# A change to a kernel

A Trainium2 kernel in Tile. Each change is traced through the code before it is run; then its result is given, and at the end why.

## The inputs

From the reference program:

~~~python
kernel_name = 'mk_adaln_d2_jaxref_r8_197e6f'
~~~

The reference program's inputs, by name, type and shape:

~~~text
L0_attn_x: float32 [16, 256, 128]
L0_attn_Wqkv: float32 [128, 384]
L0_attn_bqkv: float32 [384]
L0_attn_Wout: float32 [128, 128]
L0_attn_bout: float32 [128]
L0_attn_rel_emb: float32 [511, 8]
L0_ffn_router_w: float32 [128, 16]
L0_ffn_router_b: float32 [16]
L0_ffn_gate_up_proj: float32 [16, 128, 256]
L0_ffn_gate_up_bias: float32 [16, 256]
L0_ffn_down_proj: float32 [16, 128, 128]
L0_ffn_down_bias: float32 [16, 128]
L0_c: float32 [16, 128]
L0_wmod: float32 [128, 768]
L1_attn_Wk: float32 [128, 1024]
L1_attn_Wv: float32 [128, 1024]
L1_attn_Wo: float32 [1024, 128]
L1_attn_gate: float32 [16, 2]
L1_attn_freqs: float32 [16, 64]
L1_ffn_W_r: float32 [128, 128]
L1_ffn_W_k: float32 [128, 128]
L1_ffn_W_v: float32 [128, 128]
L1_ffn_mu_r: float32 [128]
L1_ffn_mu_k: float32 [128]
L1_c: float32 [16, 128]
L1_wmod: float32 [128, 768]
~~~

## The kernel

This version passes the check below.

~~~python
import math
from contextlib import ExitStack
import concourse.bass as bass
import concourse.tile as tile
from concourse import mybir
from concourse.bass import ts
from concourse.masks import make_identity
from concourse._compat import with_exitstack
F32 = mybir.dt.float32
AF = mybir.ActivationFunctionType
ALU = mybir.AluOpType
AX = mybir.AxisListType
ENG = mybir.EngineType
IN_ORDER = {ENG.PE, ENG.DVE, ENG.Activation, ENG.Pool}
P = 128
B, T, D = 16, 256, 128
NIT = T // P
NCH = B // 2
EPS = 1e-5
NH, DH = 16, 8
NU, NS = 2, 2
NR = NU * NS
ONES = 16
QSCALE = 1.0 / math.sqrt(DH)
ROUTED = (2, 7)
NE, TOPK = 16, 4
ALPHA, LIMIT = 1.702, 7.0
GONE = -3.0e38
HD = 1024
NJ = HD // P
PHASE = 10.0
ROUND = 12582912.0
TWO_PI = 2.0 * math.pi
TWO_PI_IN = 6.283185
PI_IN = 3.1415925
TWO_PI_HI = 6.28125
TWO_PI_LO = TWO_PI - TWO_PI_HI
@with_exitstack
def tile_adaln_two_layers(ctx: ExitStack, tc: tile.TileContext, a: dict, out: bass.AP):
    nc = tc.nc
    const = ctx.enter_context(tc.tile_pool(name="const", bufs=1))
    small = ctx.enter_context(tc.tile_pool(name="small", bufs=4))
    def load(name, shape, src):
        t = const.tile(shape, F32, tag=name, name=name)
        nc.sync.dma_start(t, src)
        return t
    ident = const.tile([P, P], F32, tag="ident", name="ident")
    make_identity(nc, ident)
    neg_half4 = const.tile([P, 4], F32, tag="neg_half4", name="neg_half4")
    nc.gpsimd.memset(neg_half4, -0.5)
    neg_half = neg_half4[:, 0:NIT]
    neg_one = const.tile([P, 4], F32, tag="neg_one", name="neg_one")
    nc.gpsimd.memset(neg_one, -1.0)
    half_pi = const.tile([P, 1], F32, tag="half_pi", name="half_pi")
    ramp = const.tile([P, NE], F32, tag="ramp", name="ramp")
    inv_sqrt_t = const.tile([P, NIT], F32, tag="inv_sqrt_t", name="inv_sqrt_t")
    def later_constants():
        nc.gpsimd.memset(half_pi, math.pi / 2)
        nc.gpsimd.iota(ramp, [[-1, NE]], base=NE, channel_multiplier=0, allow_small_or_imprecise_dtypes=True)
        nc.gpsimd.iota(inv_sqrt_t, [[P, NIT]], base=1, channel_multiplier=1, allow_small_or_imprecise_dtypes=True)
        nc.gpsimd.tensor_tensor(inv_sqrt_t, inv_sqrt_t, neg_half, ALU.pow)
    setup_pool = tc.tile_pool(name="setup", bufs=1, side="right")
    setup = setup_pool.__enter__()
    cT0 = setup.tile([P, B], F32, tag="cT0", name="cT0")
    nc.sync.dma_start(cT0, a["c0T"])
    wmod0 = setup.tile([P, 6 * D], F32, tag="wmod0", name="wmod0")
    nc.sync.dma_start(wmod0, a["wmod0"])
    x = []
    for b in range(B):
        t = const.tile([P, NIT, D], F32, tag=f"x{b}", name=f"x{b}")
        x.append(t)
    def load_x(b, queue=nc.sync):
        queue.dma_start(x[b], a["x"][b].rearrange("(i p) d -> p i d", p=P))
    load_x(0, nc.scalar)
    load_x(1, nc.scalar)
    wq = load("wq", [P, NU, P], a["wq"])
    wk = load("wk", [P, NU, P], a["wk"])
    wv = load("wv", [P, P], a["wv"])
    bq = load("bq", [P, NR], a["bq"])
    of_head = load("of_head", [P, NS], a["of_head"])
    bk = load("bk", [P, NU], a["bk"])
    rel = load("rel", [P, T], a["rel"])
    bv_col = load("bv_col", [P, 1], a["bv"])
    wout = load("wout", [P, D], a["wout"])
    bout_bc = load("bout_bc", [P, D], a["bout"].partition_broadcast(P))
    wr = load("wr", [P, NE], a["router_w"])
    br_bc = load("br_bc", [P, NE], a["router_b"].partition_broadcast(P))
    for b in range(2, B):
        load_x(b)
    freqs = load("freqs", [P, NJ], a["freqs"])
    gates = const.tile([P, NJ, 2], F32, tag="gates", name="gates")
    by_parity = a["gate"].rearrange("(j two) c -> two j c", two=2)
    for i in range(2):
        nc.sync.dma_start(gates[i * 64 : (i + 1) * 64], by_parity[i].partition_broadcast(64))
    wr_now = load("wr_now", [P, D], a["WrT"])
    wk_now = load("wk_now", [P, D], a["WkT"])
    w_v = load("w_v", [P, D], a["WvT"])
    mu_r = load("mu_r", [P, 1], a["mu_r"])
    mu_k = load("mu_k", [P, 1], a["mu_k"])
    def gated(dst, src, pool, tag):
        shape = list(dst.shape)
        sign = pool.tile(shape, F32, tag=f"{tag}_sign", name=f"{tag}_sign")
        nc.vector.tensor_scalar(sign, src, 0.0, 2.0, ALU.is_ge, ALU.mult)
        size = pool.tile(shape, F32, tag=f"{tag}_size", name=f"{tag}_size")
        nc.vector.scalar_tensor_tensor(size, sign, 1.0, src, ALU.subtract, ALU.mult)
        nc.vector.tensor_scalar(size, size, 0.25, None, ALU.max)
        nc.vector.scalar_tensor_tensor(dst, sign, 1.0, size, ALU.subtract, ALU.mult)
    mod = [const.tile([P, 6, B], F32, tag=f"mod{n}", name=f"mod{n}") for n in range(2)]
    gbT0, gaT1, gbT1 = (const.tile([P, B], F32, tag=nm, name=nm) for nm in ("gbT0", "gaT1", "gbT1"))
    ga0 = const.tile([P, B, D], F32, tag="ga0", name="ga0")
    def silu(n, c, pool):
        sig = pool.tile([P, B], F32, tag=f"silu_sig{n}", name=f"silu_sig{n}")
        nc.scalar.activation(sig, c, AF.Sigmoid)
        sc = pool.tile([P, B], F32, tag=f"silu{n}", name=f"silu{n}")
        nc.vector.tensor_mul(sc, c, sig)
        return sc
    def modulation(n, wmod, sc, ks, psum):
        pm = psum.tile([P, len(ks), B], F32, tag="m", name=f"pmod{n}_{ks[0]}")
        for i, k in enumerate(ks):
            nc.tensor.matmul(pm[:, i, :], wmod[:, ts(k, D)], sc, start=True, stop=True)
        nc.vector.tensor_copy(mod[n][:, ks[0] : ks[-1] + 1, :], pm)
        for k in (1, 4):
            if k in ks:
                nc.vector.tensor_scalar(mod[n][:, k, :], mod[n][:, k, :], 1.0, None, ALU.add)
    def figures(c, tag):
        stats = small.tile([P, 4, nc.vector.BN_STATS_DIM], F32, tag="stats", name=f"stats_{tag}_{c}")
        mv = small.tile([P, 4, nc.vector.BN_AGGR_DIM], F32, tag="mv", name=f"mv_{tag}_{c}")
        for i in range(4):
            nc.vector.bn_stats(stats[:, i, :], x[2 * c + i // 2][:, i % 2, :])
            nc.vector.bn_aggr(mv[:, i, :], stats[:, i, :])
        return mv
    def normalizer(c, mv, pool, tag):
        rstd = pool.tile([P, 4], F32, tag=f"rstd_{tag}", name=f"rstd_{tag}_{c}")
        nc.gpsimd.tensor_scalar(rstd, mv[:, :, 1], EPS, None, ALU.add)
        nc.gpsimd.tensor_tensor(rstd, rstd, neg_half4, ALU.pow)
        off = pool.tile([P, 4], F32, tag=f"mean_{tag}", name=f"mean_{tag}_{c}")
        nc.gpsimd.tensor_tensor(off, mv[:, :, 0], neg_one, ALU.mult)
        nc.gpsimd.tensor_tensor(off, off, rstd, ALU.mult)
        return rstd, off
    def normed(c, scale_off, pool, tag, place="hn3"):
        rstd, off = scale_off
        hn = pool.tile([P, 4, D], F32, tag=place, name=f"hn_{tag}_{c}")
        for i in range(4):
            nc.scalar.activation(
                hn[:, i, :],
                x[2 * c + i // 2][:, i % 2, :],
                AF.Identity,
                bias=off[:, i : i + 1],
                scale=rstd[:, i : i + 1],
            )
        return hn
    def turned(c, hn, psum, tag):
        pt = psum.tile([P, 4, P], F32, tag="m", name=f"pln_{tag}_{c}")
        for i in range(4):
            nc.tensor.transpose(pt[:, i, :], hn[:, i, :], ident)
        return pt
    def modulated(c, pt, shift, scale, dsts):
        for k in range(2):
            b = 2 * c + k
            nc.scalar.activation(
                dsts[k],
                pt[:, 2 * k : 2 * k + 2, :].rearrange("p i t -> p (i t)"),
                AF.Identity,
                bias=mod[1][:, shift, b : b + 1],
                scale=mod[1][:, scale, b : b + 1],
            )
    with ExitStack() as moe_scope:
        moe_in = moe_scope.enter_context(tc.tile_pool(name="moe_in", bufs=1))
        hT2 = [moe_in.tile([P, 2, T], F32, tag=f"hT2_{c}", name=f"hT2_{c}") for c in range(NCH)]
        def load_moe(name, shape, src):
            t = moe_in.tile(shape, F32, tag=name, name=name)
            nc.sync.dma_start(t, src)
            return t
        w_gu = load_moe("w_gu", [P, NE, 2 * D], a["gate_up"].rearrange("e h f -> h e f"))
        b_gu = load_moe("b_gu", [P, 2, NE], a["gate_up_b"])
        w_dn = load_moe("w_dn", [P, NE, D], a["down"].rearrange("e i h -> i e h"))
        b_dn = load_moe("b_dn", [NE, D], a["down_b"])
        logits = moe_in.tile([P, 4 * NCH, NE], F32, tag="logits", name="logits")
        scores_of = moe_in.tile([P, 4 * NCH, NE], F32, tag="scores", name="scores")
        score = [scores_of[:, 4 * c : 4 * c + 4, :] for c in range(NCH)]
        logit = [logits[:, 4 * c : 4 * c + 4, :] for c in range(NCH)]
        def route(c, rt):
            m = 4 * (c - ROUTED[ROUTED.index(c) - 1] if c != ROUTED[0] else c + 1)
            lg = logits[:, 4 * c + 4 - m : 4 * c + 4, :]
            shape = [P, m, NE]
            def tl(nm):
                return rt.tile([P, m, NE], F32, tag=f"rt_{nm}", name=f"rt_{nm}_{c}")
            def tl1(nm, k=0):
                return rt.tile([P, m], F32, tag=f"rt_{nm}", name=f"rt_{nm}_{c}_{k}")
            def wide(t):
                return t.unsqueeze(2).to_broadcast(shape)
            left, top = lg, None
            for k in range(TOPK):
                yield "late"
                most = tl1(f"most{min(k, 1)}", k)
                nc.vector.tensor_reduce(most, left, AX.X, ALU.max)
                top = top if k else most
                at = tl("at")
                nc.vector.tensor_tensor(at, left, wide(most), ALU.is_equal)
                nc.vector.tensor_tensor(at, at, ramp.unsqueeze(1).to_broadcast(shape), ALU.mult)
                yield "late"
                first = tl1("first", k)
                nc.vector.tensor_reduce(first, at, AX.X, ALU.max)
                nc.vector.tensor_tensor(at, at, wide(first), ALU.is_equal)
                yield "late"
                rest = tl("left")
                nc.vector.scalar_tensor_tensor(rest, at, GONE, left, ALU.mult, ALU.add)
                left = rest
            yield "late"
            chosen = tl("chosen")
            nc.vector.tensor_tensor(chosen, left, lg, ALU.not_equal)
            e = tl("exp")
            nc.vector.tensor_tensor(e, lg, wide(top), ALU.subtract)
            nc.scalar.activation(e, e, AF.Exp)
            nc.vector.tensor_tensor(e, e, chosen, ALU.mult)
            yield "late"
            total = tl1("total")
            nc.vector.tensor_reduce(total, e, AX.X, ALU.add)
            nc.vector.reciprocal(total, total)
            nc.vector.tensor_tensor(scores_of[:, 4 * c + 4 - m : 4 * c + 4, :], e, wide(total), ALU.mult)
        cross = moe_scope.enter_context(tc.tile_pool(name="cross", bufs=2))
        wide_pool = moe_scope.enter_context(tc.tile_pool(name="wide", bufs=3))
        dram = moe_scope.enter_context(tc.tile_pool(name="moe_dram", bufs=2, space=bass.MemoryType.DRAM))
        SOME = 4
        scTs, rows_, wide = {}, {}, {}
        def spread_scores(c, psum):
            psc = psum.tile([NE, 4, P], F32, tag="m", name=f"psc_{c}")
            for i in range(4):
                nc.tensor.transpose(psc[:, i, :], score[c][:, i, :], ident)
            scTs[c] = cross.tile([NE, 2 * T], F32, tag="scT", name=f"scT_{c}")
            nc.scalar.activation(scTs[c], psc.rearrange("e i t -> e (i t)"), AF.Copy, scale=1.0 / ALPHA)
            rows_[c] = dram.tile([NE, 2 * T], F32, tag="rows", name=f"scores_{c}")
            nc.sync.dma_start(rows_[c], scTs[c])
        def widened(q):
            c, h = divmod(q, NE // SOME)
            wide[q] = wide_pool.tile([P, SOME, 2 * T], F32, tag="wide", name=f"wide_{q}")
            nc.sync.dma_start(wide[q], rows_[c][h * SOME : (h + 1) * SOME, :].partition_broadcast(P))
        with ExitStack() as scope:
            ap = scope.enter_context(tc.tile_pool(name="attn", bufs=2))
            ap1 = scope.enter_context(tc.tile_pool(name="attn1", bufs=1))
            rt = scope.enter_context(tc.tile_pool(name="route", bufs=2))
            p_m = scope.enter_context(tc.tile_pool(name="pa_m", bufs=8, space=bass.MemoryType.PSUM))
            scope.enter_context(tc.manual_schedule(engines=IN_ORDER))
            home = {"psum": p_m}
            def bank(shape, nm):
                return home["psum"].tile(shape, F32, tag="m", name=nm)
            v_aug = [ap1.tile([P, 4, NH, 32], F32, tag=f"v_aug{i}", name=f"v_aug{i}") for i in range(2)]
            maxima = [ap1.tile([P, NIT, P], F32, tag=f"maxima{i}", name=f"maxima{i}") for i in range(3)]
            ga_bias = cross.tile([P, B, D], F32, tag="ga_bias", name="ga_bias", bufs=1)
            def filled(i):
                nc.gpsimd.memset(v_aug[i], 0.0)
                nc.gpsimd.memset(v_aug[i][:, :, :, DH : DH + 1], 1.0)
            sc0 = silu(0, cT0, setup)
            def rest_of_setup():
                modulation(0, wmod0, sc0, (3, 4, 5), p_m)
                pg = bank([B, D], "pgate")
                nc.tensor.matmul(pg, sc0, wmod0[:, ts(2, D)], start=True, stop=True)
                rows = setup.tile([B, D], F32, tag="rows", name="rows")
                gated(rows, pg, setup, "rows")
                there = dram.tile([B, D], F32, tag="ga_rows", name="ga_rows", bufs=1)
                nc.sync.dma_start(there, rows)
                nc.sync.dma_start(ga0, there.partition_broadcast(P))
                pb = bank([P, D], "pbias")
                nc.tensor.matmul(pb, bv_col.to_broadcast([P, P]), wout, start=True, stop=True)
                bias = ap1.tile([P, D], F32, tag="bias", name="bias")
                nc.vector.tensor_tensor(bias, pb, bout_bc, ALU.add)
                yield "late"
                gated(gbT0, mod[0][:, 5, :], setup, "gb0")
                for i in range(5):
                    yield "late"
                nc.gpsimd.tensor_scalar(b_dn, b_dn, ALPHA, None, ALU.mult)
                for q in range(4):
                    yield "late"
                    some = slice(4 * q, 4 * q + 4)
                    nc.gpsimd.tensor_tensor(
                        ga_bias[:, some, :], ga0[:, some, :], bias.unsqueeze(1).to_broadcast([P, 4, D]), ALU.mult
                    )
            qs, ks, outs = {}, {}, {}
            rounds = [(b, r) for b in range(B) for r in range(NR)]
            def scores(n):
                b, r = rounds[n]
                c, k = divmod(b, 2)
                s = [bank([P, NIT, T], f"s_{n}_{g}") for g in range(4)]
                for i in range(NIT):
                    for g in range(4):
                        rows_ = slice(32 * g, 32 * g + 32)
                        nc.tensor.matmul(
                            s[g][:, i, :],
                            qs[c][rows_, r, k, ts(i, P)],
                            ks[c][rows_, r // NS, k, :],
                            start=True,
                            stop=True,
                        )
                return s
            def row_maxima(n, s):
                mx = maxima[n % 3]
                for g in range(4):
                    nc.vector.tensor_reduce(mx[:, :, 32 * g + ONES], s[g], AX.X, ALU.max, negate=True)
                return mx
            def with_maxima(n, mx):
                b, r = rounds[n]
                c, k = divmod(b, 2)
                pm = bank([P, NIT, P], f"pmx_{n}")
                for i in range(NIT):
                    nc.tensor.transpose(pm[:, i, :], mx[:, i, :], ident)
                q2 = ap.tile([P, T], F32, tag="q2", name=f"q2_{n}")
                nc.vector.tensor_tensor(q2, qs[c][:, r, k, :], pm.rearrange("p i t -> p (i t)"), ALU.add)
                return q2
            def weights(n, q2):
                b, r = rounds[n]
                c, k = divmod(b, 2)
                e = ap.tile([P, 4, NIT, T], F32, tag="exp", name=f"exp_{n}")
                st = [bank([P, NIT, T], f"st_{n}_{g}") for g in range(4)]
                for i in range(NIT):
                    for g in range(4):
                        rows_ = slice(32 * g, 32 * g + 32)
                        nc.tensor.matmul(
                            st[g][:, i, :],
                            ks[c][rows_, r // NS, k, ts(i, P)],
                            q2[rows_, :],
                            start=True,
                            stop=True,
                        )
                for g in range(4):
                    nc.scalar.activation(e[:, g, :, :], st[g], AF.Exp, scale=QSCALE)
                return e
            def values(n, e):
                b, r = rounds[n]
                c, k = divmod(b, 2)
                u, s = divmod(r, NS)
                v_cols = v_aug[c % 2].rearrange("p i h x -> p i (h x)")
                at = 256 * u + 16 * s
                po = bank([P, T], f"po_{n}")
                for i in range(NIT):
                    for g in range(4):
                        nc.tensor.matmul(
                            po[32 * g : 32 * g + 32, :],
                            v_cols[:, 2 * k + i, at + 64 * g : at + 64 * g + 32],
                            e[:, g, i, :],
                            start=(i == 0),
                            stop=(i == NIT - 1),
                        )
                if r == 0:
                    outs[b] = cross.tile([P, NU, T], F32, tag="o", name=f"o_{b}")
                o = outs[b][:, u, :]
                if s == 0:
                    nc.scalar.copy(o, po)
                else:
                    upper = ap.tile([P, T], F32, tag="upper", name=f"upper_{n}")
                    nc.scalar.copy(upper, po)
                    nc.gpsimd.tensor_tensor(o, o, upper, ALU.add)
            def normalized(c, tag):
                stats = small.tile([P, 4, nc.vector.BN_STATS_DIM], F32, tag="stats", name=f"stats_{tag}_{c}")
                mv = small.tile([P, 4, nc.vector.BN_AGGR_DIM], F32, tag="mv", name=f"mv_{tag}_{c}")
                rstd = small.tile([P, 4], F32, tag="rstd", name=f"rstd_{tag}_{c}")
                hn = cross.tile([P, 4, D], F32, tag="hn4", name=f"hn_{tag}_{c}")
                for k in range(2):
                    for i in range(2 * k, 2 * k + 2):
                        nc.vector.bn_stats(stats[:, i, :], x[2 * c + k][:, i % 2, :])
                        nc.vector.bn_aggr(mv[:, i, :], stats[:, i, :])
                    half = rstd[:, 2 * k : 2 * k + 2]
                    nc.gpsimd.tensor_scalar(half, mv[:, 2 * k : 2 * k + 2, 1], EPS, None, ALU.add)
                    nc.gpsimd.tensor_tensor(half, half, neg_half, ALU.pow)
                    for i in range(2 * k, 2 * k + 2):
                        nc.gpsimd.tensor_scalar(
                            hn[:, i, :],
                            x[2 * c + k][:, i % 2, :],
                            mv[:, i, 0:1],
                            rstd[:, i : i + 1],
                            ALU.subtract,
                            ALU.mult,
                        )
                    yield "dve"
                return hn
            def scaled(c, hn, shift, scale, dst, tag):
                pt = bank([P, 4, P], f"pln_{tag}_{c}")
                for i in range(4):
                    nc.tensor.transpose(pt[:, i, :], hn[:, i, :], ident)
                for k in range(2):
                    b = 2 * c + k
                    nc.scalar.activation(
                        dst[:, k, :],
                        pt[:, 2 * k : 2 * k + 2, :].rearrange("p i t -> p (i t)"),
                        AF.Identity,
                        bias=mod[0][:, shift, b : b + 1],
                        scale=mod[0][:, scale, b : b + 1],
                    )
            def project(c):
                yield "dve"
                if c:
                    hn = yield from normalized(c, "a0")
                else:
                    f = normalizer(c, figures(c, "a0"), small, "a0")
                    hn = normed(c, f, cross, "a0", "hn4")
                    filled(0)
                    for t in maxima:
                        nc.gpsimd.memset(t, 0.0)
                yield "mid"
                hT = ap.tile([P, 2, T], F32, tag="hT", name=f"hT_{c}")
                h2 = hT.rearrange("p k t -> p (k t)")
                scaled(c, hn, 0, 1, hT, "a0")
                qx = ap.tile([P, NR, 2, T], F32, tag="qx", name=f"qx_{c}")
                kx = ap.tile([P, NU, 2, T], F32, tag="kx", name=f"kx_{c}")
                qs[c], ks[c] = qx, kx
                for u in range(NU):
                    yield "mid"
                    pq = bank([P, 2, T], f"pq_{c}_{u}")
                    nc.tensor.matmul(pq, wq[:, u, :], h2, start=True, stop=True)
                    for s in range(NS):
                        r = NS * u + s
                        nc.scalar.activation(
                            qx[:, r, :, :], pq, AF.Identity, bias=bq[:, r : r + 1], scale=of_head[:, s : s + 1]
                        )
                    yield "end"
                    pk = bank([P, 2, T], f"pk_{c}_{u}")
                    nc.tensor.matmul(pk, wk[:, u, :], h2, start=True, stop=True)
                    yield "take"
                    nc.vector.scalar_tensor_tensor(
                        kx[:, u, :, :],
                        pk,
                        bk[:, u : u + 1],
                        rel.unsqueeze(1).to_broadcast([P, 2, T]),
                        ALU.add,
                        ALU.add,
                    )
                yield "mid"
                pv = bank([P, 4, D], f"pv_{c}")
                for i in range(4):
                    nc.tensor.matmul(pv[:, i, :], h2[:, ts(i, P)], wv, start=True, stop=True)
                nc.scalar.copy(v_aug[c % 2][:, :, :, 0:DH], pv.rearrange("p i (h d) -> p i h d", d=DH))
            def attn_end(b):
                o = outs.pop(b)
                yield "end"
                pt = bank([P, NIT, NU, P], f"pot_{b}")
                for i in range(NIT):
                    for u in range(NU):
                        nc.tensor.transpose(pt[:, i, u, :], o[:, u, ts(i, P)], ident)
                yield "take"
                heads_ = pt.rearrange("p i u (h x) -> p i (u h) x", x=16)
                inv = small.tile([P, NIT, NH], F32, tag="inv", name=f"inv_{b}")
                nc.vector.reciprocal(inv, heads_[:, :, :, DH])
                on = cross.tile([P, NIT, NH, DH], F32, tag="heads", name=f"heads_{b}")
                nc.vector.tensor_tensor(
                    on, heads_[:, :, :, 0:DH], inv.unsqueeze(3).to_broadcast([P, NIT, NH, DH]), ALU.mult
                )
                yield "mid"
                pu = bank([P, NIT, P], f"pu_{b}")
                for i in range(NIT):
                    nc.tensor.transpose(pu[:, i, :], on[:, i, :, :].rearrange("p h d -> p (h d)"), ident)
                oT = cross.tile([P, NIT, P], F32, tag="oT", name=f"oT_{b}")
                nc.scalar.copy(oT, pu)
                yield "end"
                py = bank([P, NIT, D], f"py_{b}")
                for i in range(NIT):
                    nc.tensor.matmul(py[:, i, :], oT[:, i, :], wout, start=True, stop=True)
                yield "take"
                y = cross.tile([P, NIT, D], F32, tag="y", name=f"y_{b}")
                wide = [P, NIT, D]
                nc.vector.tensor_tensor(y, py, ga0[:, b, :].unsqueeze(1).to_broadcast(wide), ALU.mult)
                nc.gpsimd.tensor_tensor(x[b], x[b], ga_bias[:, b, :].unsqueeze(1).to_broadcast(wide), ALU.add)
                nc.gpsimd.tensor_tensor(x[b], x[b], y, ALU.add)
            def routed(c):
                pl = bank([P, 4, NE], f"pl_{c}")
                h2 = hT2[c].rearrange("p k t -> p (k t)")
                for i in range(4):
                    nc.tensor.matmul(pl[:, i, :], h2[:, ts(i, P)], wr, start=True, stop=True)
                return pl
            def with_bias(c, pl):
                nc.vector.tensor_tensor(logit[c], pl, br_bc.unsqueeze(1).to_broadcast([P, 4, NE]), ALU.add)
            def chunk_end(c):
                yield from attn_end(2 * c + 1)
                yield "dve"
                hn = yield from normalized(c, "f0")
                yield "mid"
                scaled(c, hn, 3, 4, hT2[c], "f0")
                yield "end"
                pl = routed(c)
                yield "take"
                with_bias(c, pl)
                if c in ROUTED:
                    start(route(c, rt), rank=2)
            tasks = []
            def start(steps, rank=1):
                tasks.append([next(steps), steps, rank])
                tasks.sort(key=lambda t: t[2])
            def take_step(place, all_of_them=False):
                for t in list(tasks):
                    if t[0] == place:
                        t[0] = next(t[1], None)
                        if t[0] is None:
                            tasks.remove(t)
                        if not all_of_them:
                            return
            start(project(0), rank=0)
            take_step("dve")
            modulation(0, wmod0, sc0, (0, 1), p_m)
            start(rest_of_setup(), rank=2)
            for place in ("mid", "mid", "end", "take"):
                take_step(place)
            filled(1)
            later_constants()
            def first_scores(c):
                yield "mid"
                spread_scores(c, p_m)
                if c == 0:
                    widened(0)
                    widened(1)
            q2s, es = {}, {}
            for n in range(len(rounds) + 2):
                if n < len(rounds):
                    if n % (2 * NR) == 0 and rounds[n][0] + 2 < B:
                        start(project(rounds[n][0] // 2 + 1), rank=0)
                    if n in (len(rounds) - NR, len(rounds) - NR + 1):
                        start(first_scores(n - (len(rounds) - NR)))
                    s = scores(n)
                    take_step("dve")
                    mx = row_maxima(n, s)
                else:
                    take_step("dve")
                if 1 <= n <= len(rounds):
                    es[n - 1] = weights(n - 1, q2s.pop(n - 1))
                if n >= 3 and rounds[n - 3][1] == NR - 1:
                    b = rounds[n - 3][0]
                    start(chunk_end(b // 2) if b % 2 else attn_end(b))
                if n >= 2:
                    values(n - 2, es.pop(n - 2))
                take_step("mid")
                take_step("end")
                take_step("take", True)
                if n < len(rounds):
                    q2s[n] = with_maxima(n, mx)
                take_step("late")
            take_step("take", True)
        setup_pool.__exit__(None, None, None)
        late = ctx.enter_context(tc.tile_pool(name="late", bufs=1, side="right"))
        lp = ctx.enter_context(tc.tile_pool(name="norm1", bufs=2, side="right"))
        fp = ctx.enter_context(tc.tile_pool(name="figures1", bufs=NCH, side="right"))
        def load_late(name, shape, src):
            t = late.tile(shape, F32, tag=name, name=name)
            nc.sync.dma_start(t, src)
            return t
        w_k1 = load_late("w_k1", [P, HD], a["Wk"])
        w_v1 = load_late("w_v1", [P, HD], a["Wv"])
        w_assoc = load_late("w_assoc", [P, NJ, D], a["Wo"].rearrange("(j p) f -> p j f", p=P))
        with ExitStack() as scope:
            mp = scope.enter_context(tc.tile_pool(name="moe", bufs=2))
            mp3 = scope.enter_context(tc.tile_pool(name="moe3", bufs=3))
            behind = scope.enter_context(tc.tile_pool(name="behind", bufs=2))
            p_g, p_u, p_acc, p_m = (
                scope.enter_context(tc.tile_pool(name=nm, bufs=n, space=bass.MemoryType.PSUM))
                for nm, n in (("pe_g", 3), ("pe_u", 2), ("pe_acc", 2), ("pe_m", 1))
            )
            scope.enter_context(tc.manual_schedule(engines=IN_ORDER))
            N = 2 * T
            accs, work = {}, {}
            def gate_up(n):
                c, e = divmod(n, NE)
                h2 = hT2[c].rearrange("p k t -> p (k t)")
                pg = p_g.tile([P, N], F32, tag="g", name=f"pg_{n}")
                nc.tensor.matmul(pg, w_gu[:, e, 0 : 2 * D : 2], h2, start=True, stop=True)
                pu = p_u.tile([P, N], F32, tag="u", name=f"pup_{n}")
                nc.tensor.matmul(pu, w_gu[:, e, 1 : 2 * D : 2], h2, start=True, stop=True)
                g = mp3.tile([P, N], F32, tag="g", name=f"g_{n}")
                nc.vector.tensor_scalar(g, pg, b_gu[:, 0, e : e + 1], LIMIT, ALU.add, ALU.min)
                u = mp3.tile([P, N], F32, tag="u", name=f"u_{n}", bufs=4)
                nc.scalar.activation(u, pu, AF.Identity, bias=b_gu[:, 1, e : e + 1])
                nc.scalar.activation(pg, g, AF.Silu, scale=ALPHA)
                nc.gpsimd.tensor_scalar(u, u, LIMIT, -LIMIT, ALU.min, ALU.max)
                work[n] = pg, u
            def act(n):
                c, e = divmod(n, NE)
                pg, u = work.pop(n)
                nc.vector.scalar_tensor_tensor(u, u, 1.0, pg, ALU.add, ALU.mult)
                nc.gpsimd.tensor_tensor(u, u, wide[n // SOME][:, n % SOME, :], ALU.mult)
                work[n] = u
            def down(n):
                c, e = divmod(n, NE)
                if e == 0:
                    accs[c] = p_acc.tile([P, N], F32, tag="acc", name=f"acc_{c}")
                    nc.tensor.matmul(accs[c], b_dn, scTs[c], start=True, stop=False)
                nc.tensor.matmul(accs[c], w_dn[:, e, :], work.pop(n), start=False, stop=(e == NE - 1))
            def chunk_end1(c):
                acc = accs.pop(c)
                o = mp.tile([P, 2, T], F32, tag="o", name=f"o_{c}")
                for k in range(2):
                    b = 2 * c + k
                    nc.scalar.activation(o[:, k, :], acc[:, ts(k, T)], AF.Identity, scale=gbT0[:, b : b + 1])
                return o
            def into_stream(c, o):
                pt = p_m.tile([P, 2, NIT, D], F32, tag="m", name=f"pmo_{c}")
                for k in range(2):
                    for i in range(NIT):
                        nc.tensor.transpose(pt[:, k, i, :], o[:, k, ts(i, P)], ident)
                for k in range(2):
                    b = 2 * c + k
                    nc.vector.tensor_tensor(x[b], pt[:, k], x[b], ALU.add)
            times = mp.tile([P, T], F32, tag="times", name="times", bufs=1)
            nc.gpsimd.iota(times, [[1, T]], base=0, channel_multiplier=0, allow_small_or_imprecise_dtypes=True)
            def prepare():
                cT1 = mp.tile([P, B], F32, tag="cT1", name="cT1", bufs=1)
                nc.sync.dma_start(cT1, a["c1T"])
                wmod1 = mp.tile([P, 6 * D], F32, tag="wmod1", name="wmod1", bufs=1)
                nc.sync.dma_start(wmod1, a["wmod1"])
                yield
                yield
                sc1 = silu(1, cT1, behind)
                yield
                modulation(1, wmod1, sc1, tuple(range(6)), p_m)
                yield
                gated(gaT1, mod[1][:, 2, :], behind, "ga1")
                yield
                gated(gbT1, mod[1][:, 5, :], behind, "gb1")
                yield
                for p in range(NJ // 2):
                    theta = mp.tile([P, 2, T], F32, tag="theta", name=f"theta{p}", bufs=1)
                    for k in range(2):
                        nc.scalar.activation(theta[:, k, :], times, AF.Copy, scale=freqs[:, 2 * p + k : 2 * p + k + 1])
                    yield
                    turns = mp.tile([P, 2, T], F32, tag="turns", name=f"turns{p}", bufs=1)
                    nc.scalar.activation(turns, theta, AF.Copy, bias=ROUND, scale=1.0 / TWO_PI)
                    yield
                    nc.scalar.activation(turns, turns, AF.Copy, bias=-ROUND)
                    yield
                    for part in (TWO_PI_HI, TWO_PI_LO):
                        nc.vector.scalar_tensor_tensor(theta, turns, -part, theta, ALU.mult, ALU.add)
                        yield
                    nc.vector.tensor_scalar(rotor[:, 2 * p : 2 * p + 2, 1, :], theta, PI_IN, -PI_IN, ALU.min, ALU.max)
                    yield
                for j in range(NJ):
                    for w, i in ((w_pos, 0), (w_assoc, 1)):
                        nc.scalar.activation(w[:, j, :], w_assoc[:, j, :], AF.Copy, scale=gates[:, j, i : i + 1])
                        yield
                for h in range(2):
                    nc.scalar.activation(w_k1[:, ts(h, 512)], w_k1[:, ts(h, 512)], AF.Copy, scale=PHASE / TWO_PI)
                    yield
                for w, mu, rest, t in ((wr_now, mu_r, rest_r, wr_before), (wk_now, mu_k, rest_k, wk_before)):
                    nc.gpsimd.tensor_scalar(rest, mu, -1.0, 1.0, ALU.mult, ALU.add)
                    yield
                    nc.scalar.activation(t, w, AF.Copy, scale=rest)
                    yield
                    nc.scalar.activation(w, w, AF.Copy, scale=mu)
                    yield
                tokens(0)
                yield
                pt = turned(0, hns.pop(0), p_m, "a1")
                yield
                into_tokens(0, pt)
            hTs, figs, hns = {}, {}, {}
            def tokens(c):
                hns[c] = normed(c, figs.pop(c), lp, "a1")
            def into_tokens(c, pt):
                hTs[c] = lp.tile([P, 2, T], F32, tag="hT3", name=f"hT3_{c}")
                modulated(c, pt, 0, 1, [hTs[c][:, k, :] for k in range(2)])
            def turn_rotor(j):
                cos, sin = rotor[:, j, 0, :], rotor[:, j, 1, :]
                nc.scalar.activation(cos, sin, AF.Abs)
                nc.scalar.activation(cos, cos, AF.Sin, bias=half_pi, scale=-1.0)
                nc.scalar.activation(sin, sin, AF.Sin)
            rotor = late.tile([P, NJ, 2, T], F32, tag="rotor", name="rotor")
            w_pos = late.tile([P, NJ, D], F32, tag="w_pos", name="w_pos")
            rest_r, rest_k = (late.tile([P, 1], F32, tag=f"rest_{n}", name=f"rest_{n}") for n in "rk")
            wr_before, wk_before = (late.tile([P, D], F32, tag=f"w{n}_before", name=f"w{n}_before") for n in "rk")
            ready = prepare()
            home.update(psum=p_m)
            def last_end():
                c = NCH - 1
                for place in attn_end(2 * c + 1):
                    yield
                    if place != "end":
                        yield
                mv = figures(c, "f0")
                yield
                f = normalizer(c, mv, small, "f0")
                yield
                yield
                hn = normed(c, f, lp, "f0")
                yield
                scaled(c, hn, 3, 4, hT2[c], "f0")
                yield
                yield
                pl = routed(c)
                yield
                with_bias(c, pl)
                yield from route(c, behind)
            tasks.append([None, last_end(), 1])
            def go_on():
                for t in tasks[:1]:
                    try:
                        next(t[1])
                    except StopIteration:
                        tasks.remove(t)
            total = NCH * NE
            for n in range(total + 4):
                if n < total:
                    gate_up(n)
                if 1 <= n <= total:
                    act(n - 1)
                if 3 <= n <= total + 2:
                    down(n - 3)
                c, e = divmod(n, NE)
                if e == 2 and c:
                    o = chunk_end1(c - 1)
                if e == 3 and c:
                    into_stream(c - 1, o)
                if e == 5 and c:
                    mv = figures(c - 1, "a1")
                if e == 7 and c:
                    figs[c - 1] = normalizer(c - 1, mv, fp, "a1")
                if e == 7 and 1 <= c < NCH - 1:
                    spread_scores(c + 1, p_m)
                if n % SOME == 0 and n + 2 * SOME < total:
                    widened(n // SOME + 2)
                if n >= 1:
                    go_on()
                if n > 2 * NE:
                    next(ready, None)
                if n == total:
                    assert next(ready, None) is None
                    turn_rotor(0)
                    turn_rotor(1)
    with ExitStack() as scope:
        hp = scope.enter_context(tc.tile_pool(name="holo", bufs=2))
        hp1 = scope.enter_context(tc.tile_pool(name="holo1", bufs=1))
        p_keep, ps_m, p_x, p_out, p_mem = (
            scope.enter_context(tc.tile_pool(name=nm, bufs=n, space=bass.MemoryType.PSUM))
            for nm, n in (("ph_keep", 1), ("ph_m", 2), ("ph_x", 1), ("ph_out", 1), ("ph_mem", 1))
        )
        scope.enter_context(tc.manual_schedule(engines=IN_ORDER))
        phasor = []
        for i in range(3):
            t = hp1.tile([P, 2, 2, T + 1], F32, tag=f"phasor{i}", name=f"phasor{i}")
            nc.gpsimd.memset(t[:, :, :, 0:1], 0.0)
            phasor.append(t)
        keep = p_keep.tile([P, 4, T], F32, tag="keep", name="keep")
        nc.vector.memset(keep, 1.0)
        nc.vector.memset(keep[:, :, 0:1], 0.0)
        both = [P, 2, 2, T]
        pos, work = {}, {}
        steps = [(c, j) for c in range(NCH) for j in range(NJ)]
        def projected(n):
            c, j = steps[n]
            hT = hTs[c].rearrange("p k t -> p (k t)")
            pk = ps_m.tile([P, 2 * T], F32, tag="m", name=f"pk1_{n}")
            pv = ps_m.tile([P, 2 * T], F32, tag="m", name=f"pv1_{n}")
            whole = hp.tile([P, 2 * T], F32, tag="whole", name=f"whole_{n}")
            v = hp.tile([P, 2, T], F32, tag="v", name=f"v_{n}")
            def keys():
                nc.tensor.matmul(pk, w_k1[:, ts(j, P)], hT, start=True, stop=True)
                nc.scalar.activation(whole, pk, AF.Copy, bias=ROUND)
            def values():
                nc.tensor.matmul(pv, w_v1[:, ts(j, P)], hT, start=True, stop=True)
                nc.scalar.copy(v.rearrange("p k t -> p (k t)"), pv)
            for part in (keys, values) if n else (values, keys):
                part()
            work[n] = {"pk": pk, "whole": whole, "v": v}
        def phases(n):
            w = work[n]
            off = hp.tile([P, 2, T], F32, tag="off", name=f"off_{n}")
            flat = off.rearrange("p k t -> p (k t)")
            nc.vector.scalar_tensor_tensor(flat, w["whole"], ROUND, w["pk"], ALU.subtract, ALU.subtract)
            cs = phasor[n % 3]
            nc.scalar.activation(cs[:, 1, :, 1:], off, AF.Sin, scale=-TWO_PI_IN)
            nc.scalar.activation(off, off, AF.Abs)
            nc.scalar.activation(cs[:, 0, :, 1:], off, AF.Sin, bias=half_pi, scale=-TWO_PI_IN)
        def rot(n):
            return rotor[:, steps[n][1], :, :].unsqueeze(2).to_broadcast(both)
        def binders(n):
            w = work[n]
            v2 = w["v"].unsqueeze(1).to_broadcast(both)
            for nm, bind in (("pos", rot(n)), ("assoc", phasor[n % 3][:, :, :, 0:T])):
                w[nm] = hp.tile(both, F32, tag=f"bound_{nm}", name=f"bound_{nm}_{n}")
                nc.gpsimd.tensor_tensor(w[nm], v2, bind, ALU.mult)
        def summed(n, nm, dst):
            nc.vector.tensor_tensor_scan(
                dst.rearrange("p s k t -> p (s k t)"),
                keep.rearrange("p s t -> p (s t)"),
                work[n][nm].rearrange("p s k t -> p (s k t)"),
                0.0,
                ALU.mult,
                ALU.add,
            )
        def out_project(n, i, w, m):
            c, j = steps[n]
            if c not in pos:
                pos[c] = p_out.tile([P, 2 * T], F32, tag="out", name=f"pout_{c}")
            for k in range(2):
                nc.tensor.matmul(
                    pos[c],
                    w[:, j, :],
                    m[:, k, :, :].rearrange("p k t -> p (k t)"),
                    start=(j == 0 and i == 0 and k == 0),
                    stop=(j == NJ - 1 and i == 1 and k == 1),
                )
        def gated_out(c):
            po = pos.pop(c)
            o = hp.tile([P, 2, T], F32, tag="oT3", name=f"oT3_{c}")
            for k in range(2):
                b = 2 * c + k
                nc.scalar.activation(o[:, k, :], po[:, ts(k, T)], AF.Identity, scale=gaT1[:, b : b + 1])
            return o
        def with_tokens_first(c, o, nm):
            pt = p_x.tile([P, 2, NIT, D], F32, tag="m", name=f"{nm}_{c}")
            for k in range(2):
                for i in range(NIT):
                    nc.tensor.transpose(pt[:, k, i, :], o[:, k, ts(i, P)], ident)
            return pt
        def into_stream(c, pt):
            for k in range(2):
                b = 2 * c + k
                for i in range(NIT):
                    nc.vector.scalar_tensor_tensor(
                        x[b][:, i, :], pt[:, k, i, :], inv_sqrt_t[:, i : i + 1], x[b][:, i, :], ALU.mult, ALU.add
                    )
        shifted = []
        for i in range(2):
            t = hp1.tile([P, 2, T + 1], F32, tag=f"shifted{i}", name=f"shifted{i}")
            nc.gpsimd.memset(t[:, :, 0:1], 0.0)
            shifted.append(t)
        mix = {}
        def mixed(c, w_now, w_before, nm):
            hz = shifted[c % 2]
            p = p_x.tile([P, 2, T], F32, tag="m", name=f"{nm}_{c}")
            nc.tensor.matmul(p, w_now, hz[:, :, 1:], start=True, stop=False)
            nc.tensor.matmul(p, w_before, hz[:, :, 0:T], start=False, stop=True)
            mix[c] = p
        def mix_spread(c):
            mix[c] = normalizer(c, mix[c], small, "f1")
        def mix_norm(c):
            mix[c] = normed(c, mix[c], hp, "f1", "hn_f1")
        def mix_tokens(c):
            hz = shifted[c % 2]
            modulated(c, mix[c], 3, 4, [hz[:, k, 1:] for k in range(2)])
        def mix_squares(c):
            ka = hp.tile([P, 2, T], F32, tag="ka", name=f"ka_{c}")
            nc.scalar.activation(ka, mix[c], AF.Relu)
            nc.scalar.activation(ka, ka, AF.Square)
            mix[c, "ka"] = ka
        def mix_sigmoid(c):
            r = hp.tile([P, 2, T], F32, tag="r", name=f"r_{c}")
            nc.scalar.activation(r, mix[c], AF.Sigmoid)
            mix[c, "r"] = r
        def mix_values(c):
            pv = p_x.tile([P, 2, T], F32, tag="m", name=f"pv2_{c}")
            nc.tensor.matmul(pv, w_v, mix.pop((c, "ka")), start=True, stop=True)
            mix[c] = pv
        def mix_gated(c):
            pv, r = mix[c], mix.pop((c, "r"))
            for k in range(2):
                b = 2 * c + k
                nc.vector.scalar_tensor_tensor(
                    r[:, k, :], pv[:, k, :], gbT1[:, b : b + 1], r[:, k, :], ALU.mult, ALU.mult
                )
            mix[c] = r
        def mix_out(c):
            pt = mix.pop(c)
            for k in range(2):
                b = 2 * c + k
                nc.vector.tensor_tensor(x[b], pt[:, k], x[b], ALU.add)
                nc.sync.dma_start(out[b].rearrange("(i p) d -> p i d", p=P), x[b])
        last = len(steps) - 1
        projected(0)
        phases(0)
        projected(1)
        phases(1)
        binders(0)
        for n in range(last + 12):
            c, j = divmod(n, NJ)
            now = c - 1 if 0 <= c - 1 < NCH and j >= 2 else None
            gone = c - 2 if 0 <= c - 2 < NCH and j <= 2 else None
            mixing = now is not None
            if n + 2 <= last:
                projected(n + 2)
            if j == 4 and c + 1 < NCH:
                into_tokens(c + 1, pt_tokens)
            if mixing and j == 5:
                mix_tokens(now)
            if mixing and j == 6:
                mix_squares(now)
            if mixing and j == 7:
                mix_sigmoid(now)
            if n <= last:
                mem = p_mem.tile(both, F32, tag="mem", name=f"mem_{n}")
                m_pos = hp.tile(both, F32, tag="m_pos", name=f"m_pos_{n}")
                m_assoc = hp.tile(both, F32, tag="sum_assoc", name=f"sum_assoc_{n}")
                work[n]["m"] = m_assoc
                if n:
                    summed(n, "assoc", m_assoc)
                summed(n, "pos", mem)
                nc.vector.tensor_tensor(m_pos, mem, rot(n), ALU.mult)
                if n == 0:
                    summed(n, "assoc", m_assoc)
            if mixing and j == 3:
                mix_spread(now)
            if 1 <= n <= last + 1:
                m = work.pop(n - 1)["m"]
                nc.gpsimd.tensor_tensor(m, m, phasor[(n - 1) % 3][:, :, :, 1:], ALU.mult)
            if n + 1 <= last:
                binders(n + 1)
            if 1 <= n <= last + 1:
                out_project(n - 1, 1, w_assoc, m)
                if j == 0:
                    o = gated_out(c - 1)
            if n + 2 <= last:
                phases(n + 2)
            if n + 2 < NJ:
                turn_rotor(n + 2)
            if n <= last:
                out_project(n, 0, w_pos, m_pos)
            if n == 1:
                mv = figures(NCH - 1, "a1")
            if n == 2:
                figs[NCH - 1] = normalizer(NCH - 1, mv, fp, "a1")
            if j == 0:
                if gone is not None:
                    mix_gated(gone)
                if 1 <= c <= NCH:
                    pho = with_tokens_first(c - 1, o, "pho")
            if j == 1:
                if 1 <= c <= NCH:
                    into_stream(c - 1, pho)
                if gone is not None:
                    mix[gone] = with_tokens_first(gone, mix[gone], "py2")
            if j == 2:
                if gone is not None:
                    mix_out(gone)
                if c + 1 < NCH:
                    tokens(c + 1)
                if mixing:
                    mix[now] = figures(now, "f1")
            if j == 3:
                if c + 1 < NCH:
                    pt_tokens = turned(c + 1, hns.pop(c + 1), p_x, "a1")
                if mixing:
                    mix_norm(now)
            if mixing and j == 4:
                mix[now] = turned(now, mix[now], p_x, "f1")
            if mixing and j == 5:
                mixed(now, wk_now, wk_before, "pk2")
            if mixing and j == 6:
                mixed(now, wr_now, wr_before, "pr2")
            if mixing and j == 7:
                mix_values(now)
def _layout(inputs):
    import numpy as np
    g = {k: np.asarray(v) for k, v in inputs.items()}
    f = np.float32
    def at_heads(v):
        o = np.zeros(v.shape[:-1] + (NU, 4, 32), f)
        v = v.reshape(v.shape[:-1] + (NU, NS, 4, DH))
        for s in range(NS):
            o[..., :, :, s * DH : (s + 1) * DH] = v[..., :, s, :, :]
        return o
    of_head = np.zeros((4, 32, NS), f)
    for s in range(NS):
        of_head[:, s * DH : (s + 1) * DH, s] = 1.0
    def paired(v):
        return v.reshape(v.shape[:-1] + (NU, NS, 4, DH)).swapaxes(-3, -2).reshape(v.shape)
    wqkv, bqkv = g["L0_attn_Wqkv"], g["L0_attn_bqkv"]
    bq = at_heads(bqkv[:D])
    bq = np.stack([np.where(of_head[None, :, :, s] > 0, bq, f(0)) for s in range(NS)], 1)
    bk = at_heads(bqkv[D : 2 * D])
    bk[..., ONES] = 1.0
    rel = np.zeros((4, 32, T), f)
    for s in range(NS):
        rel[:, s * DH : (s + 1) * DH, 1:] = g["L0_attn_rel_emb"][: T - 1].T[None]
    a = {
        "c0T": g["L0_c"].T,
        "wmod0": g["L0_wmod"],
        "x": g["L0_attn_x"],
        "wq": at_heads(wqkv[:, :D]).reshape(D, NU, P),
        "wk": at_heads(wqkv[:, D : 2 * D]).reshape(D, NU, P),
        "wv": paired(wqkv[:, 2 * D :]),
        "bq": bq.reshape(NR, P).T,
        "bk": bk.reshape(NU, P).T,
        "of_head": of_head.reshape(P, NS),
        "rel": rel.reshape(P, T),
        "bv": paired(bqkv[2 * D :])[:, None],
        "wout": paired(g["L0_attn_Wout"].T).T,
        "bout": g["L0_attn_bout"],
        "router_w": g["L0_ffn_router_w"],
        "router_b": g["L0_ffn_router_b"],
        "c1T": g["L1_c"].T,
        "wmod1": g["L1_wmod"],
        "freqs": g["L1_attn_freqs"].reshape(NJ, P).T,
        "gate_up": g["L0_ffn_gate_up_proj"],
        "gate_up_b": g["L0_ffn_gate_up_bias"].reshape(NE, D, 2).transpose(1, 2, 0),
        "down": g["L0_ffn_down_proj"],
        "down_b": g["L0_ffn_down_bias"],
        "Wk": g["L1_attn_Wk"],
        "Wv": g["L1_attn_Wv"],
        "Wo": g["L1_attn_Wo"],
        "gate": g["L1_attn_gate"],
        "WrT": g["L1_ffn_W_r"].T,
        "WkT": g["L1_ffn_W_k"].T,
        "WvT": g["L1_ffn_W_v"].T,
        "mu_r": g["L1_ffn_mu_r"][:, None],
        "mu_k": g["L1_ffn_mu_k"][:, None],
    }
    return {k: np.ascontiguousarray(v) for k, v in a.items()}
def kernel(**inputs):
    import concourse.bacc as _bacc
    import concourse.tile as _tile
    from concourse import mybir as _mybir
    from concourse.bass_utils import run_bass_kernel_spmd as _run
    nc = _bacc.Bacc("TRN2", target_bir_lowering=False, num_devices=1)
    arrays, args = {}, {}
    for name, v in _layout(inputs).items():
        arrays[f"in_{name}_dram"] = v
        args[name] = nc.dram_tensor(
            f"in_{name}_dram", v.shape, _mybir.dt.from_np(v.dtype), kind="ExternalInput"
        ).ap()
    out = nc.dram_tensor("out_0_dram", (B, T, D), F32, kind="ExternalOutput").ap()
    with _tile.TileContext(nc) as tc:
        tile_adaln_two_layers(tc, args, out)
    r = _run(nc, [arrays], core_ids=[0])
    return r.results[0]["out_0_dram"]
~~~

## The check

Each version is built for the chip and then run in the instruction-level simulator with its race detector on. The run must end, and the outputs must be finite and agree with the reference within bounds. A version can fail by a data race, a semaphore race, a deadlock, NaN or inf, wrong values, a read of memory that it has not written, or a refusal by the build. The simulator fills memory that was never written with NaN and refuses most reads of bytes that still belong to an earlier tile. Tile gives a tile its slot at its first write; tiles of one tag take their slots in the order in which the code first writes them, while other ready work may be reordered; a deadlock over slots is found when the kernel is built. The race detector takes semaphore waits and drains, with what follows from them, as order. Queue order serves between TensorE's matmuls and transposes, except in the row-tile case below; on another engine it does not order a compute instruction's write after an earlier compute instruction's read, whatever the distance. It also counts as data races, when nothing orders them, two engines on one PSUM bank and 32-partition quadrant, reads included; two matmuls from different row tiles of one tiling mode into one bank and quadrant; and two Pool instructions in which different Q7 cores both read or both write the same 16 partitions, the cores being counted from each operand's start partition. A wait on an engine's compute instruction covers its earlier compute instructions. Most reads of SBUF or PSUM bytes last written under another tensor's name are refused, padding included.

## Change 1, to the kernel above

~~~diff
--- before.py
+++ after.py
@@ -449,6 +449,7 @@
                     nc.tensor.transpose(pu[:, i, :], on[:, i, :, :].rearrange("p h d -> p (h d)"), ident)
                 oT = cross.tile([P, NIT, P], F32, tag="oT", name=f"oT_{b}")
                 nc.scalar.copy(oT, pu)
+                yield "after"
                 yield "end"
                 py = bank([P, NIT, D], f"py_{b}")
                 for i in range(NIT):
@@ -473,6 +474,7 @@
                 hn = yield from normalized(c, "f0")
                 yield "mid"
                 scaled(c, hn, 3, 4, hT2[c], "f0")
+                yield "after"
                 yield "end"
                 pl = routed(c)
                 yield "take"
@@ -529,6 +531,7 @@
                 take_step("take", True)
                 if n < len(rounds):
                     q2s[n] = with_maxima(n, mx)
+                take_step("after", True)
                 take_step("late")
             take_step("take", True)
         setup_pool.__exit__(None, None, None)
~~~

### Trace

1. The hunks, in order.
 - `attn_end` gains `yield "after"` between `nc.scalar.copy(oT, pu)` and the existing `yield "end"`. It touches the lifetime of cross tag "oT" (2 slots).
 - `chunk_end` gains `yield "after"` between `scaled(...)` and `yield "end"`. It touches when `routed(c)` takes its bank and when `logit[c]` is written.
 - The round loop gains `take_step("after", True)` after `with_maxima` and before `take_step("late")`.
 - No shape, operand, tag or bank count changes. `attn_end` is also iterated by `last_end`, which no hunk mentions.

2. Does any task stall at "after"? The new call takes every such task each round, so a "mid" step in round n becomes "end" in round n and runs in n+1. The cost is one round.

3. Steady rounds, t = n mod 8. `project` (rank 0) uses "dve" at t=0,1,2, "mid" at t=2..5 and "end" at t=3,4. An even `attn_end` starts at t=6 and a `chunk_end` at t=2. The first ones: `attn_end(0)` runs pt at 6, oT at 7, py at 8. `chunk_end(0)` runs pt at 10, waits for "mid" until 14, runs py at 15, gets "dve" at 19,20,21, `scaled` at 22, `routed` at 23. `chunk_end(1)`, started at 18, gets "mid" at 23 and py at 24; `attn_end(4)` started at 22 gets "mid" at 24 and py at 25. The pattern then repeats each 8 rounds with no growing backlog.

4. Could a two-slot tag deadlock from this delay?
 - "oT": at n=24 `attn_end(4)` writes its oT before the py of `chunk_end(1)` reads its own. Two are live, two slots exist, and the next comes several rounds later.
 - "heads": written at t=2 and t=6, read at t=7 and the next t=0. Two at most.
 - "hn4": project's is written at t=0,1 and read at t=2; the chunk's is written at t=3,4 and read at t=6.
 - "o": allocated at n=4b+2, its transposes still run at 4b+6, before `o_{b+2}` at 4b+10.
 Closed.

5. Is a PSUM bank now held across rounds? Each "end" bank (pt, py, pl, pk) is read by `take_step("take", True)` of the same round. pu and the bank of `scaled` are read inside their own step. The new yields fall after those reads, so the eight-slot rotation never waits on a reader emitted later.

6. Are data still emitted in order? `normalized(c)` in `chunk_end` needs both x updates. `attn_end(2c)` starts four rounds earlier at equal rank and finishes by t=1, before "dve" at t=3. `chunk_end(2)` starts at 26 and ends at 39. `route(2)` has 14 late steps, 39 to 52, before `first_scores(0)` at 60. Project keeps rank 0, so qs, ks and v_aug keep their rounds.

7. Do the last tasks finish within n ≤ 65? `chunk_end(5)` runs py at 56, "dve" at 57,58,59, `scaled` at 59, `routed` at 60. `chunk_end(6)` starts at 58, loses "mid" at 59, copies oT at 60, runs py at 61, "dve" at 62,63,64, `scaled` at 64, `routed` and `with_bias` at 65. `first_scores` take "mid" at 61 and 62. `attn_end(14)` starts at 62, copies oT at 63, runs py at 64. `range(len(rounds) + 2)` ends at 65, so `tasks` is empty, with no round to spare.

8. `last_end` treats "after" by `if place != "end": yield`, adding two trips. Steps by n: pt 2, on 4, pu and oT 6, py 9, y and figures 11, normalizer 12, normed 14, scaled 15, routed 17, with_bias 18. Here "pe_m" has one bank. Could another tile enter between a write and its read? The first other users are `into_stream` at n=19 and `spread_scores(2)` at 23. pl is written at 17 and read at 18, so it clears by one trip: `with_bias` precedes the transposes of n=19 in emission.

9. `route(7)` then runs 19 to 32. Its scores are first read by `spread_scores(3)` at n=39, and hT2[7] is read from n=112. `ready` begins at n=33, so its p_m and "behind" use does not overlap the route. Its own count and the assertion are untouched.

10. Races: every moved access goes through Tile tiles, whose dependencies follow emission order, and no emission order between a write and its read is reversed. The memory is written under the same names before the reads.

11. Forecast: pass. The riskiest places are the drained tail, closed by "end" and "take" at n=65, and pl in the single "pe_m" bank, closed by `with_bias(c, pl)` at n=18 before `into_stream` at 19.

Verdict before the run: it passes the check (chance of passing: 94 in 100).

### Result

The version passed the check. It also gave the right result on a Trainium2 chip.

## Why change 1 passed

A near version produced NaN or inf:

~~~text
NonfiniteError: psc_0_4194 has 8192 nan elements, 100%
~~~

From that version to this one:

~~~diff
--- before.py
+++ after.py
@@ -450,5 +450,5 @@
                 oT = cross.tile([P, NIT, P], F32, tag="oT", name=f"oT_{b}")
                 nc.scalar.copy(oT, pu)
-                yield "late"
+                yield "after"
                 yield "end"
                 py = bank([P, NIT, D], f"py_{b}")
@@ -475,5 +475,5 @@
                 yield "mid"
                 scaled(c, hn, 3, 4, hT2[c], "f0")
-                yield "late"
+                yield "after"
                 yield "end"
                 pl = routed(c)
@@ -532,4 +532,5 @@
                 if n < len(rounds):
                     q2s[n] = with_maxima(n, mx)
+                take_step("after", True)
                 take_step("late")
             take_step("take", True)
~~~

The weak point is router work that must be emitted before it is read. `scores_of` for chunks 0 to 2 is written only by the last of 14 steps of `route(2)`, and `spread_scores(0)` reads it at n=61. Tile orders accesses as the code emits them; a read emitted before its only write has nothing to wait for.

`take_step("late")` moves one task a round, lowest rank first. The added yields sit in rank 1 tasks, while `start(route(c, rt), rank=2)` puts the router behind them. With "after" and `take_step("after", True)`, those tasks spend no "late" step: the route runs at n=39 to 52, nine rounds early.

In the near version the same yields read "late". By hand count, rank 1 takes the step at 39, 40, 46 to 48, 54 to 56, 59 and 60. The route gets 41 to 45, 49 to 53, 57, 58, 61 and 62, so its scores come at 62, after the "mid" of 61. `psc_0_4194 has 8192 nan elements, 100%` matches: 16 × 4 × 128 = 8192, every score of chunk 0 unwritten.

The deciding rule comes from the code's step dispatcher; the message confirms the unwritten source.

The trace in hindsight. The forecast was right. Step 6 decided it: `route(2)` takes 14 late steps, 39 to 52, ahead of `first_scores(0)`. Step 7, with that task's "mid" at 61, and the tail ending at 65, completes it. One clause of step 9 is false: `hT2[7]` is not first read at n=112, since `routed(7)` reads it at n=17, after `scaled` writes it at 15; n=112 is the first read by `gate_up`. The order still holds, and the other steps stand. The recount agrees on the `last_end` trips (pl at 17, `with_bias` at 18, route 19 to 32) and on chunk 6's tail. Step 6 does not say why the separate label matters: under "late" the rank 2 route would have starved. The run settles the doubts over slots, the single "pe_m" bank and the empty `tasks`, and the chip run gave the right result too. No step rested on left-out lines.

To carry over. When a yield is added to cooperatively stepped emission, count which lower-ranked tasks lose steps under its label, and check that each still emits its write before the fixed round that reads it.
